# A change to a kernel

A Trainium2 kernel in raw Bass. Each change is traced through the code before it is run; then its result is given, and at the end why.

## The inputs

From the reference program:

~~~python
kernel_name = 'mk_conv_preact_d2_conv_nchw256_r2_5adcac'
_drawn_inputs = setup_inputs
def setup_inputs(seed: int=0):
    np.random.seed(seed)
    _w = jnp.asarray
    def _rec_inputs():
        import jax
        import jax.numpy as jnp
        _gk = jax.random.key(seed)
        x = -0.0003929 + 0.9999 * jax.random.normal(jax.random.fold_in(_gk, 1), (16, 128, 32, 32), jnp.float32)
        return x
    x = _rec_inputs()
    def _L0_conv_setup():
        import jax, jax.numpy as jnp
        import numpy as np
        from jax import lax
        BN_EPS = 1e-05
        key = jax.random.key(seed)
        ks = jax.random.split(key, 4)
        B, C1, H, W = (16, 128, 32, 32)
        E, C2, K = (4, 128, 3)
        x = jax.random.normal(ks[0], (B, C1, H, W), dtype=jnp.float32)
        w_route = jax.random.normal(ks[1], (E, C1), dtype=jnp.float32) * 0.02
        b_route = jnp.zeros((E,), dtype=jnp.float32)
        w_experts = jax.random.normal(ks[2], (E, C2, C1, K, K), dtype=jnp.float32) * 0.02
        bn_gamma = jnp.ones((C2,), dtype=jnp.float32)
        bn_beta = jnp.zeros((C2,), dtype=jnp.float32)
        bn_mean = jnp.zeros((C2,), dtype=jnp.float32)
        bn_var = jnp.ones((C2,), dtype=jnp.float32)
        return {'x': x, 'w_route': w_route, 'b_route': b_route, 'w_experts': w_experts, 'bn_gamma': bn_gamma, 'bn_beta': bn_beta, 'bn_mean': bn_mean, 'bn_var': bn_var}
    _L0_conv_all = _L0_conv_setup()
    _L0_conv_in = {k: v for k, v in _L0_conv_all.items() if k in ('w_route', 'b_route', 'w_experts', 'bn_gamma', 'bn_beta', 'bn_mean', 'bn_var')}
    del _L0_conv_all
    def _L1_conv_setup():
        import jax, jax.numpy as jnp
        import numpy as np
        key = jax.random.key(seed)
        kx, kw = jax.random.split(key)
        x = jax.random.normal(kx, (32, 128, 56, 56), dtype=jnp.float32)
        W = jax.random.normal(kw, (128, 128, 3, 3), dtype=jnp.float32)
        return {'x': x, 'W': W}
    _L1_conv_all = _L1_conv_setup()
    _L1_conv_in = {k: v for k, v in _L1_conv_all.items() if k in ('W',)}
    del _L1_conv_all
    return {'x': x, 'L0_conv_w_route': _L0_conv_in['w_route'], 'L0_conv_b_route': _L0_conv_in['b_route'], 'L0_conv_w_experts': _L0_conv_in['w_experts'], 'L0_conv_bn_gamma': _L0_conv_in['bn_gamma'], 'L0_conv_bn_beta': _L0_conv_in['bn_beta'], 'L0_conv_bn_mean': _L0_conv_in['bn_mean'], 'L0_conv_bn_var': _L0_conv_in['bn_var'], 'L1_conv_W': _L1_conv_in['W']}
def setup_inputs(seed=0):
    import zlib
    import numpy as np
    out = dict(_drawn_inputs(seed))
    spreads = {'L0_conv_b_route': (0.0, 0.381),
     'L0_conv_bn_gamma': (1.0, 0.2),
     'L0_conv_bn_beta': (0.0, 0.1),
     'L0_conv_bn_mean': (0.0, 0.1),
     'L0_conv_bn_var': (1.0, 0.2)}
    factors = {'L0_conv_w_route': 52.774}
    for name, (base, spread) in spreads.items():
        noise = np.random.default_rng([zlib.crc32(name.encode()), seed]).standard_normal(out[name].shape)
        drawn = base * np.exp(spread * noise) if base else spread * noise
        out[name] = jnp.asarray(drawn.astype(out[name].dtype))
    for name, factor in factors.items():
        out[name] = (out[name] * factor).astype(out[name].dtype)
    return out
~~~

## The kernel

This version passes the check below. Parts that the changes do not touch are left out, as marked.

~~~python
from contextlib import ExitStack
import numpy as np
import concourse.bass as bass
from concourse import mybir
F32 = mybir.dt.float32
F16 = mybir.dt.float16
I32 = mybir.dt.int32
ALU = mybir.AluOpType
ACT = mybir.ActivationFunctionType
B, C, H, W = 16, 128, 32, 32
E, K = 4, 3
HW = H * W
GSIZE = 4
PH = H + 2
KCO = K * C
BANK = 512
GN_EPS = 1e-5
BN_EPS = 1e-5
ACT_SCALE = 256.0
ROOT_HW = 32.0
TILES, TROWS = H // 4, 4
# ... lines 22 to 27 left out
DIRECT_PARTS = ((G1, (1,)), (G1, (0, 2)), (G0, (0, 1, 2)), (G2, (0, 1, 2)))
TAP_ORDER = (4, 3, 5, 1, 0, 2, 7, 6, 8)
MID, IN = 0, 1
LAG = 3
CHAINS = B + LAG
# ... lines 33 to 39 stand in the diff
    out_v = out.rearrange("b c h w -> b c (h w)")
    we_v = w_experts.rearrange("p k e x o -> p k e (x o)")
    x_quarters = x.rearrange("b c (s h) w -> b s c (h w)", s=QUARTERS)
    ws_v = w_sign.rearrange("p y x o -> p (y x o)")
    with ExitStack() as ctx:
        def sb(name, shape, dt=F32):
            return ctx.enter_context(nc.sbuf_tensor(name, shape, dt))
        def psum(name, shape):
            return ctx.enter_context(nc.psum_tensor(name, shape, F32))
        def sem(name):
            return ctx.enter_context(nc.semaphore(name))
        X = sb("X", [C, B * HW])
        we = sb("we", [C, E, K, KCO])
        U = [sb(f"U{p}", [C, K, KCO]) for p in range(RING)]
        UM = [sb(f"UM{p}", [C, 4, KCO]) for p in range(2)]
        even = sb("even", [C, 2, KCO])
        xn = [sb(f"xn{p}", [C, PH, W]) for p in range(RING)]
        e_rows = sb("e_rows", [C, TILES, TROWS, W])
# ... lines 58 to 80 left out
        bn_full = sb("bn_full", [C, 1])
        bn_mscale = sb("bn_mscale", [C, 1])
        bn_shift = sb("bn_shift", [C, 1])
        bn_direct = sb("bn_direct", [C, 1])
# ... lines 85 to 92 stand in the diff
        var = sb("var", [C, CHAINS, 2])
        dev = sb("dev", [C, B])
        dev2 = sb("dev2", [C, CHAINS, 2])
        spread = sb("spread", [C, CHAINS, 2])
        ve = sb("ve", [C, CHAINS, 2])
        rstd = sb("rstd", [C, CHAINS, 2])
        nbias = sb("nbias", [C, CHAINS, 2])
        ysum = sb("ysum", [C, B])
        zr = sb("zr", [C, B])
        pooled = sb("pooled", [C, B, E])
        th = sb("th", [C, B, E])
        route = sb("route", [C, B, E])
        pb = psum("pb", [C, TILES, 2, W])
        pa = psum("pa", [C, TILES, 2, W])
# ... lines 107 to 109 left out
        ps = psum("ps", [C, BANK])
# ... lines 111 to 115 left out
        zeroed = sem("zeroed")
# ... lines 117 to 122 left out
        route_prm_ready = sem("route_prm_ready")
        ws_ready = sem("ws_ready")
        parts_ready = sem("parts_ready")
        agg_ready = sem("agg_ready")
        nm_in_ready = sem("nm_in_ready")
        nm_mid_ready = sem("nm_mid_ready")
        var_in_ready = sem("var_in_ready")
        var_mid_ready = sem("var_mid_ready")
        gnm_ready = sem("gnm_ready")
        dev_ready = sem("dev_ready")
        dev2_ready = sem("dev2_ready")
        spread_ready = sem("spread_ready")
        gvar_ready = sem("gvar_ready")
        ve_ready = sem("ve_ready")
        rstd_ready = sem("rstd_ready")
        nbias_mid_ready = sem("nbias_mid_ready")
        nbias_in_ready = sem("nbias_in_ready")
        zr_ready = sem("zr_ready")
        pooled_ready = sem("pooled_ready")
# ... lines 142 to 148 stand in the diff
        kernel_ready = sem("kernel_ready")
        e_ready = sem("e_ready")
        f_ready = sem("f_ready")
        v_ready = sem("v_ready")
        direct_ready = sem("direct_ready")
        m_ready = sem("m_ready")
        minus_ready = sem("minus_ready")
        sums_ready = sem("sums_ready")
        outer_ready = sem("outer_ready")
# ... lines 158 to 163 stand in the diff
        lo_ready = sem("lo_ready")
        conv_ready = sem("conv_ready")
        evacuated = sem("evacuated")
        h_stored = [sem(f"h_stored{i}") for i in range(B - LATE)]
        out_added = [sem("out_added0"), sem("out_added1")]
# ... lines 169 to 175 stand in the diff
            n = HW // QUARTERS
            return img(0)[:, q * n:(q + 1) * n]
        def flat(ap):
            return ap.rearrange("p a b -> p (a b)")
        def flat3(ap):
            return ap.rearrange("p t k w -> p (t k w)")
        def wait(eng, s, n):
            if n > 0:
                eng.wait_ge(s, n)
# ... lines 185 to 190 left out
        def kernel_part(u, part):
            g, taps = DIRECT_PARTS[part]
            row = u[:, g, :].rearrange("p (k n) -> p k n", k=K)
            return row[:, taps[0]:taps[-1] + 1:max(taps[-1] - taps[0], 2) if len(taps) == 2 else 1, :]
        def direct_bank(i):
            return (pc, pd)[i + 2 - ND]
        def cols(c):
            return (IN if c < LAG else MID), (2 if c < B else 1)
        def small_bank(c):
            return pc[:, c - 1, :] if c in (1, 2) else ps[:]
        def gnm(c, a, b):
            return small_bank(c)[:, 2 * c + a:2 * c + b]
# ... lines 203 to 209 stand in the diff
            return sum(1 for j in DVE_RESIDUAL if j < i)
        def wait_h(eng, i):
            if i == B - 1:
                eng.wait_ge(h_ready, h_before(i) + 2)
            elif i in DVE_RESIDUAL:
                eng.wait_ge(h_ready, h_before(i) + 1)
            else:
# ... lines 217 to 222 stand in the diff
            if i == B - 1:
                return ((BANK, BANK + BANK // 2), (0, BANK), (BANK + BANK // 2, HW))
            return ((0, BANK), (BANK, HW))
        def conv_psum(first, last):
            bank = first // BANK
            if last - first < BANK and last == HW:
# ... lines 229 to 234 left out
        def _(sp):
            def load(i):
                sp.dma_start(img(i), x_v[i, :, :]).then_inc(x_loaded[i], 16)
            def load_row(slot, row):
                sp.dma_start(we[:, :, slot, :], we_v[:, row, :, :]).then_inc(we_loaded[slot], 16)
# ... lines 240 to 265 left out
        def _(pool):
# ... lines 267 to 271 left out
            def residual(i):
                pool.wait_ge(silu_ready, silus(i))
                g.dma_start(img(i), flat3(y[i % 2][:]), accum_op=ALU.add).then_inc(added[i % 2], 16)
# ... lines 275 to 300 left out
        def _(pe):
            mm_ = nc.tensor.matmul
            def warm(products):
                for n in range(products):
                    mm_(pd[:, 0, 0:C], ones[:], ones[:], start=True, stop=True)
            def group_means(c):
                a, b = cols(c)
                if b > IN:
                    pe.wait_ge(nm_in_ready, c + 1)
                if a == MID:
                    pe.wait_ge(nm_mid_ready, c - LAG + 1)
                if c > 2:
                    wait(pe, nbias_mid_ready, c - LAG)
                    pe.wait_ge(nbias_in_ready, min(c, B))
                    pe.wait_ge(dev_ready, min(c, B))
                    pe.wait_ge(th_ready, min(c, B))
                mm_(gnm(c, a, b), gsum[:], nm[:, c, a:b], start=True, stop=True).then_inc(gnm_ready, 1)
            def group_vars(c):
                a, b = cols(c)
                pe.wait_ge(spread_ready, columns_to(c))
                mm_(gvar(c, a, b), gmat[:], spread[:, c, a:b], start=True, stop=True).then_inc(gvar_ready, 1)
            def route_logits(i):
                pe.wait_ge(pooled_ready, i + 1)
                mm_(logits(i), ones[:], pooled[:, i, :], start=True, stop=True).then_inc(logits_ready, 1)
            def direct_part(i, part, half):
# ... lines 326 to 332 stand in the diff
                for kx in taps:
                    c0, c1 = reach(kx, 0, W, W)
                    mm = mm_(rows[:, r0 - half * (H // 2):r1 - half * (H // 2), c0:c1],
                             U[i % RING][:, slot, kx * C:(kx + 1) * C],
                             xn[i % RING][:, r0 + ky:r1 + ky, c0 + kx - 1:c1 + kx - 1],
                             start=(part == 0), stop=(last and kx == taps[-1]))
# ... lines 339 to 346 left out
            def minus_points(t):
                r = rank(t)
                pe.wait_ge(v_ready, 5 * r + 2)
                wait(pe, minus_ready, r)
# ... lines 351 to 362 left out
            def end_points(t):
                r = rank(t)
                pe.wait_ge(v_ready, 5 * r + 5)
                wait(pe, y_ready, 4 * r)
# ... lines 367 to 369 left out
            def product(i, part, tap, first, last):
                ky, kx = tap // K, tap % K
                r0, r1 = reach(ky, first // W, last // W, H)
                c0, c1 = reach(kx, 0, W, W)
                rows = conv_psum(first, last).rearrange("p (h w) -> p h w", w=W)
                mm = mm_(rows[:, r0 - first // W:r1 - first // W, c0:c1], ws[:, tap * C:(tap + 1) * C],
                         (hi, lo)[part][i % 2][:, r0 + ky - 1:r1 + ky - 1, c0 + kx - 1:c1 + kx - 1],
# ... lines 377 to 398 stand in the diff
                    if part == 0 and (first, last) == three:
                        pe.wait_ge(sums_ready, 2 * (B - ND))
                    for tap in TAP_ORDER:
                        product(i, part, tap, first, last)
            pe.wait_ge(zeroed, 2)
# ... lines 404 to 416 stand in the diff
            direct_part(0, 2, 0)
            group_means(2)
            direct_part(0, 2, 1)
            group_vars(2)
# ... lines 421 to 423 left out
            for t in range(1, B + 1):
                c = t + LAG - 1
                if t < B:
# ... lines 427 to 432 left out
                    if t == 1:
                        group_vars(c)
                    end_points(t)
                if t == 1:
# ... lines 437 to 454 stand in the diff
            activation = nc.scalar.activation
            def mean_in(i):
                act.wait_ge(x_loaded[i], 16)
                wait(act, nm_in_ready, i)
                activation(junk["mean"][:], img(i), ACT.Identity, scale=-1.0 / (HW * ROOT_HW),
                           accum_out=nm[:, i, IN:IN + 1]).then_inc(nm_in_ready, 1)
            def var_in(i):
                act.wait_ge(nm_in_ready, i + 1)
                wait(act, var_in_ready, i)
                activation(junk["var"][:], img(i), ACT.Square, bias=nm[:, i, IN:IN + 1], scale=1.0 / ROOT_HW,
                           accum_out=var[:, i, IN:IN + 1]).then_inc(var_in_ready, 1)
            def mean_mid(i):
                c = i + LAG
                act.wait_ge(silu_ready, silus(i))
                activation(nm[:, c, MID:MID + 1], ysum[:, i:i + 1], ACT.Identity, bias=nm[:, i, IN:IN + 1],
                           scale=-1.0 / (HW * ROOT_HW)).then_inc(nm_mid_ready, 1)
            def var_mid(i):
                c = i + LAG
                wait_h(act, i)
                act.wait_ge(nm_mid_ready, i + 1)
# ... lines 475 to 499 stand in the diff
                activation(ve[:, c, a:b], gvar(c, a, b), ACT.Identity, bias=epsilon[:, 0:1],
                           scale=1.0 / ACT_SCALE ** 2).then_inc(ve_ready, 1)
            def bias(c, k):
                act.wait_ge(rstd_ready, c + 1)
                activation(nbias[:, c, k:k + 1], gnm(c, k, k + 1), ACT.Copy,
# ... lines 505 to 510 stand in the diff
                if i - RING >= ND:
                    act.wait_ge(v_ready, 5 * (rank(i - RING) + 1))
                elif i - RING >= 0:
                    act.wait_ge(direct_ready, 2 * (i - RING + 1))
                normalise_rows(i, 0, H)
            def normalise_rows(i, first, last):
                act.wait_ge(nbias_in_ready, i + 1)
                activation(xn[i % RING][:, 1 + first:1 + last, :],
                           img(i).rearrange("p (h w) -> p h w", h=H)[:, first:last, :], ACT.Identity,
                           bias=nbias[:, i, IN:IN + 1], scale=rstd[:, i, IN:IN + 1]).then_inc(xn_ready, 1)
            def routing(i):
                act.wait_ge(logits_ready, i + 1)
                activation(th[:, i, :], logits(i), ACT.Tanh, scale=0.5).then_inc(th_ready, 1)
                act.wait_ge(th_ready, i + 1)
                activation(route[:, i, :], th[:, i, :], ACT.Copy, bias=0.5, scale=0.5).then_inc(route_ready, 1)
            def mix(i):
                act.wait_ge(route_ready, i + 1)
                if i - RING >= ND:
                    act.wait_ge(m_ready, 3 * (rank(i - RING) + 1))
                elif i - RING >= 0:
                    act.wait_ge(direct_ready, 2 * (i - RING + 1))
                for g in range(K):
                    act.wait_ge(we_loaded[g], 16)
                activation(flat(U[i % RING][:]), flat(we[:, 0, :, :]), ACT.Copy,
                           scale=route[:, i, 0:1]).then_inc(mix_first, 1)
            def mix_first_part(i, part):
                act.wait_ge(route_ready, i + 1)
                act.wait_ge(we_loaded[DIRECT_PARTS[part][0]], 16)
                activation(kernel_part(U[i % RING], part), kernel_part(we[:, 0, :, :], part), ACT.Copy,
                           scale=route[:, i, 0:1]).then_inc(mix_first, 1)
            def sign_weights():
                act.wait_ge(ws_loaded, 16)
                activation(ws[:], ws_raw[:], ACT.Sign).then_inc(ws_ready, 1)
            def copy_minus(t):
                r = rank(t)
                act.wait_ge(m_ready, 3 * r + 1)
                wait(act, sums_ready, 2 * r)
                activation(minus[:], flat3(pb[:]), ACT.Copy).then_inc(minus_ready, 1)
            def silu(i):
                if i == 0:
                    act.wait_ge(bn_ready, 5)
                if i < ND:
                    act.wait_ge(direct_ready, 2 * (i + 1))
                    activation(flat3(y[i % 2][:]), flat(direct_bank(i)[:]), ACT.Silu, bias=bn_shift[:, 0:1],
                               scale=bn_direct[:, 0:1], accum_out=ysum[:, i:i + 1]).then_inc(silu_ready, 1)
                elif i < B - 1:
                    act.wait_ge(y_ready, 4 * (rank(i) + 1))
                    activation(flat3(y[i % 2][:]), flat3(y[i % 2][:]), ACT.Silu, bias=bn_shift[:, 0:1],
                               scale=bn_tiles[:, 0:1], accum_out=ysum[:, i:i + 1]).then_inc(silu_ready, 1)
                else:
# ... lines 561 to 574 stand in the diff
            def split_hn(i):
                c = i + LAG
                wait(act, lo_ready, i)
                activation(hn[:], img(i), ACT.Identity, bias=nbias[:, c, MID:MID + 1],
                           scale=rstd[:, c, MID:MID + 1]).then_inc(hn_ready, 1)
            def evacuate(i):
# ... lines 581 to 583 left out
                activation(ev[i % 2][:], flat(pc[:]), ACT.Copy, scale=1.0 / ACT_SCALE).then_inc(evacuated, 1)
            for q in (1, 3):
                act.dma_start(quarter(q), x_quarters[0, q, :, :]).then_inc(x_quarter_loaded[q], 16)
            act.wait_ge(zeroed, 1)
            activation(warm_out[:], nhalf[:, 0:1], ACT.Silu)
            act.wait_ge(zeroed, 3 + RING)
# ... lines 590 to 608 stand in the diff
            var_in(2)
# ... lines 610 to 615 stand in the diff
            routing(2)
# ... lines 617 to 632 stand in the diff
                    evacuate(t - 2)
                bias(c, MID)
                split_hi(t - 1)
                if c < B:
                    bias(c, IN)
# ... lines 638 to 645 left out
                    mean_in(c + 1)
                if c < B:
                    routing(c)
# ... lines 649 to 655 stand in the diff
            split_hn(B - 1)
        @block.vector
        def _(dve):
            v = nc.vector
            def group_matrix():
# ... lines 661 to 664 left out
                v.scalar_tensor_tensor(out=gsum[:], in0=gdist[:], scalar=0.0, in1=gge[:], op0=ALU.is_le,
                                       op1=ALU.mult).then_inc(gmat_ready, 1)
                dve.wait_ge(gmat_ready, 1)
                v.tensor_scalar(gmat[:], gsum[:], 1.0 / ROOT_HW, None, ALU.mult).then_inc(gmat_ready, 1)
            def parameters():
                dve.wait_ge(prm_loaded, 16)
                v.tensor_scalar(bn_ve[:], prm[:, P_VAR:P_VAR + 1], BN_EPS, None, ALU.add).then_inc(bn_ve_ready, 1)
                v.tensor_scalar(bshare[:], prm[:, P_BROUTE:P_BROUTE + E], 1.0 / C, None, ALU.mult) \
# ... lines 673 to 713 stand in the diff
                if e == 1:
                    dve.wait_ge(mix_first, firsts_before(i) + 1)
                else:
                    dve.wait_ge(mixed, mixes_before(i) + e - 1)
                v.scalar_tensor_tensor(out=flat(U[i % RING][:]), in0=flat(we[:, e, :, :]), scalar=route[:, i, e:e + 1],
                                       in1=flat(U[i % RING][:]), op0=ALU.mult, op1=ALU.add).then_inc(mixed, 1)
            def even_rows(i):
# ... lines 721 to 723 left out
                dve.wait_ge(mixed, mixes_before(i + 1))
                v.tensor_tensor(even[:, 0, :], u[:, G0, :], u[:, G2, :], ALU.add).then_inc(even_ready, 1)
                v.scalar_tensor_tensor(out=even[:, 1, :], in0=u[:, G2, :], scalar=4.0, in1=u[:, G0, :],
                                       op0=ALU.mult, op1=ALU.add).then_inc(even_ready, 1)
            def kernel_rows(i, sign):
                if i < ND or i >= B:
                    return
                u, um, r = U[i % RING], UM[i % 2], rank(i)
                first = M1 if sign < 0 else P1
                dve.wait_ge(even_ready, 2 * r + 1)
                v.tensor_tensor(um[:, first, :], even[:, 0, :], u[:, G1, :], ALU.subtract if sign < 0 else ALU.add) \
                 .then_inc(kernel_ready, 1)
# ... lines 736 to 749 stand in the diff
                if i < ND or i >= B:
                    return
                r, vi = rank(i), V[i % 2]
                dve.wait_ge(e_ready, r + 1)
                v.tensor_tensor(vi[:, :, M1, :], e_rows[:, :, 2, :], e_rows[:, :, 1, :], ALU.subtract) \
                 .then_inc(v_ready, 1)
                dve.wait_ge(f_ready, r + 1)
                v.scalar_tensor_tensor(out=vi[:, :, M2, :], in0=f_rows[:, :, 0, :], scalar=-2.0,
                                       in1=f_rows[:, :, 1, :], op0=ALU.mult, op1=ALU.add).then_inc(v_ready, 1)
                v.tensor_tensor(vi[:, :, P1, :], e_rows[:, :, 2, :], e_rows[:, :, 1, :], ALU.add) \
                 .then_inc(v_ready, 1)
                v.scalar_tensor_tensor(out=vi[:, :, P2, :], in0=f_rows[:, :, 0, :], scalar=2.0,
                                       in1=f_rows[:, :, 1, :], op0=ALU.mult, op1=ALU.add).then_inc(v_ready, 1)
# ... lines 763 to 771 left out
            def inverse_inner(t):
# ... lines 773 to 784 left out
                v.scalar_tensor_tensor(out=yt[:, :, 1, :], in0=diffs[:, :, 1, :], scalar=-0.5, in1=diffs[:, :, 0, :],
                                       op0=ALU.mult, op1=ALU.add).then_inc(y_ready, 1)
                v.tensor_tensor(yt[:, :, 2, :], sums[:, :, 0, :], sums[:, :, 1, :], ALU.subtract).then_inc(y_ready, 1)
            def inverse_outer(t):
# ... lines 789 to 791 left out
                for a, b in ((0, TILES // 2), (TILES // 2, TILES)) if t == B - 1 else ((0, TILES),):
                    for k, row, scale in ((0, 0, K_ZERO), (1, 3, K_INF)):
                        v.scalar_tensor_tensor(out=yt[:, a:b, row, :], in0=pe_[:, a:b, k, :], scalar=scale,
                                               in1=outer[:, a:b, k, :], op0=ALU.mult, op1=ALU.add) \
                         .then_inc(y_ready, 1)
            def residual(i):
                dve.wait_ge(silu_ready, silus(i))
                v.tensor_tensor(img(i), flat3(y[i % 2][:]), img(i), ALU.add).then_inc(h_ready, 1)
# ... lines 800 to 816 stand in the diff
            def output_part(i, n):
                first, last = out_parts(i)[n]
                dve.wait_ge(conv_ready, 2 * i + 1 + n)
                part = img(i)[:, first:last]
                v.scalar_tensor_tensor(out=part, in0=conv_psum(first, last), scalar=1.0 / ACT_SCALE, in1=part,
                                       op0=ALU.mult, op1=ALU.add).then_inc(out_ready, 1)
            group_matrix()
# ... lines 824 to 866 stand in the diff
                mix(t + 1, 3)
                even_rows(t + 1)
                kernel_rows(t + 1, -1)
# ... lines 870 to 895 left out
~~~

## The check

Each version is built for the chip and then run in the instruction-level simulator with its race detector on. The run must end, and the outputs must be finite and agree with the reference within bounds. A version can fail by a data race, a semaphore race, a deadlock, NaN or inf, wrong values, a read of memory that it has not written, or a refusal by the build. The simulator fills memory that was never written with NaN and refuses most reads of bytes that still belong to an earlier tile.

## Change 1, to the kernel above

~~~diff
--- before.py
+++ after.py
@@ -33,7 +33,7 @@
 LATE = 2
 RING = 3
 QUARTERS = 4
-WARM = (7, 3)
+WARM = (9, 2, 4, 8)
 P_GAMMA, P_BETA, P_MEAN, P_VAR, P_WROUTE, P_BROUTE, P_COLS = 0, 1, 2, 3, 4, 8, 12
 def build(nc, x, w_experts, w_sign, params, out):
     x_v = x.rearrange("b c h w -> b c (h w)")
@@ -85,8 +85,13 @@
         bn_tiles = sb("bn_tiles", [C, 1])
         bshare = sb("bshare", [C, E])
         wroute = sb("wroute", [C, E])
-        parts = {i: sb(f"parts{i}", [C, n, 6]) for i, n in ((0, QUARTERS), (1, 2), (B - 1, 2))}
-        agg = {i: sb(f"agg{i}", [C, 2]) for i in (0, 1, B - 1)}
+        parts = {i: sb(f"parts{i}", [C, n, 6]) for i, n in ((0, QUARTERS), (1, 2))}
+        agg = {i: sb(f"agg{i}", [C, 2]) for i in (0, 1)}
+        first_dev = sb("first_dev", [C, E])
+        last_nm = sb("last_nm", [C, 1])
+        last_ysum = sb("last_ysum", [C, 1])
+        last_var = sb("last_var", [C, 1])
+        last_spread = sb("last_spread", [C, 1])
         junk = {n: sb(f"junk_{n}", [C, HW]) for n in ("mean", "var", "mid")}
         warm_out = sb("warm_out", [C, 1])
         nm = sb("nm", [C, CHAINS, 2])
@@ -142,7 +147,9 @@
         logits_ready = sem("logits_ready")
         th_ready = sem("th_ready")
         route_ready = sem("route_ready")
+        first_dev_ready = sem("first_dev_ready")
         xn_ready = sem("xn_ready")
+        xn_low_ready = sem("xn_low_ready")
         mix_first = sem("mix_first")
         mixed = sem("mixed")
         even_ready = sem("even_ready")
@@ -158,6 +165,8 @@
         y_ready = sem("y_ready")
         silu_ready = sem("silu_ready")
         added = [sem("added0"), sem("added1")]
+        last_nm_ready = sem("last_nm_ready")
+        last_spread_ready = sem("last_spread_ready")
         h_ready = sem("h_ready")
         hi_ready = sem("hi_ready")
         hn_ready = sem("hn_ready")
@@ -169,7 +178,7 @@
         out_ready = sem("out_ready")
         stored = sem("stored")
         ND = 1
-        DVE_RESIDUAL = (0, B - 2, B - 1)
+        DVE_RESIDUAL = (0, B - 1)
         def img(i):
             return X[:, i * HW:(i + 1) * HW]
         def quarter(q):
@@ -203,7 +212,7 @@
         def gvar(c, a, b):
             return small_bank(c)[:, 64 + 2 * c + a:64 + 2 * c + b]
         def logits(c):
-            return small_bank(c)[:, 128 + E * c:128 + E * (c + 1)]
+            return flat3(pa[:])[:, 0:E] if c == 0 else small_bank(c)[:, 128 + E * c:128 + E * (c + 1)]
         def dma_added_before(i):
             return sum(1 for j in range(i % 2, i, 2) if j not in DVE_RESIDUAL)
         def h_before(i):
@@ -217,6 +226,8 @@
                 eng.wait_ge(added[i % 2], 16 * (dma_added_before(i) + 1))
         def silus(i):
             return i + 1 + (i == B - 1)
+        def his(i):
+            return i + 2 + (i == B - 1)
         def columns_to(c):
             return sum(cols(k)[1] - cols(k)[0] for k in range(c + 1))
         def out_parts(i):
@@ -326,7 +337,9 @@
                 slot, taps = DIRECT_PARTS[part]
                 ky = {G0: 0, G1: 1, G2: 2}[slot]
                 last = part == len(DIRECT_PARTS) - 1
-                pe.wait_ge(xn_ready, 1 if i == part == half == 0 else i + 2)
+                pe.wait_ge(xn_ready, i + 1)
+                if i == 0 and half == 1:
+                    pe.wait_ge(xn_low_ready, 1)
                 pe.wait_ge(mixed, mixes_before(i) + (E - 1) * (part + 1))
                 r0, r1 = reach(ky, half * (H // 2), (half + 1) * (H // 2), H)
                 rows = direct_bank(i)[:, half, :].rearrange("p (h w) -> p h w", w=W)
@@ -377,22 +390,24 @@
                          start=(part == 0 and tap == TAP_ORDER[0]), stop=(part == 1 and tap == TAP_ORDER[-1]))
                 if part == 1 and tap == TAP_ORDER[-1]:
                     mm.then_inc(conv_ready, 1)
-            def sign_half(i, part, half):
-                if half == 0:
-                    pe.wait_ge((hi_ready, lo_ready)[part], i + 1)
-                    if part == 0:
+            def sign_half(i, part, half, taps=TAP_ORDER):
+                if part == 0:
+                    pe.wait_ge(hi_ready, 1 if i == half == 0 else his(i))
+                    if half == 0:
                         wait(pe, evacuated, min(i, B - LATE))
-                for tap in TAP_ORDER:
+                else:
+                    pe.wait_ge(lo_ready, i + 1)
+                for tap in taps:
                     product(i, part, tap, half * BANK, (half + 1) * BANK)
             def sign_conv_last():
                 i = B - 1
                 one, two, three = out_parts(i)
                 for part, (first, last) in ((0, two), (0, one), (1, one), (1, two), (0, three), (1, three)):
                     if part == 0 and (first, last) == two:
-                        pe.wait_ge(hi_ready, B)
+                        pe.wait_ge(hi_ready, his(i) - 1)
                         pe.wait_ge(out_ready, 1)
                     if part == 0 and (first, last) == one:
-                        pe.wait_ge(hi_ready, B + 1)
+                        pe.wait_ge(hi_ready, his(i))
                         pe.wait_ge(out_ready, 2)
                     if part == 1 and (first, last) == one:
                         pe.wait_ge(lo_ready, B)
@@ -404,13 +419,15 @@
             warm(WARM[0])
             pe.wait_ge(gmat_ready, 2)
             group_means(0)
+            warm(WARM[1])
             group_vars(0)
+            warm(WARM[2])
+            group_means(1)
             route_logits(0)
-            group_means(1)
-            group_vars(1)
-            warm(WARM[1])
+            warm(WARM[3])
             direct_part(0, 0, 0)
             direct_part(0, 0, 1)
+            group_vars(1)
             direct_part(0, 1, 0)
             route_logits(1)
             direct_part(0, 1, 1)
@@ -437,18 +454,22 @@
                     pe.wait_ge(ws_ready, 1)
                 if t == B:
                     sign_conv_last()
+                elif t == B - 1:
+                    sign_half(t - 1, 0, 0)
+                    sign_half(t - 1, 0, 1, TAP_ORDER[:5])
+                    group_means(c + 1)
+                    sign_half(t - 1, 0, 1, TAP_ORDER[5:])
+                    sign_half(t - 1, 1, 0, TAP_ORDER[:5])
+                    group_vars(c + 1)
+                    sign_half(t - 1, 1, 0, TAP_ORDER[5:])
+                    sign_half(t - 1, 1, 1)
                 else:
                     sign_half(t - 1, 0, 0)
                     sign_half(t - 1, 0, 1)
                     if c < B:
                         route_logits(c)
-                    if t == B - 1:
-                        group_means(c + 1)
                     sign_half(t - 1, 1, 0)
-                    if t < B - 1:
-                        group_means(c + 1)
-                    else:
-                        group_vars(c + 1)
+                    group_means(c + 1)
                     sign_half(t - 1, 1, 1)
         @block.scalar
         def _(act):
@@ -475,25 +496,62 @@
                 wait(act, var_mid_ready, i)
                 activation(junk["mid"][:], img(i), ACT.Square, bias=nm[:, c, MID:MID + 1], scale=1.0 / ROOT_HW,
                            accum_out=var[:, c, MID:MID + 1]).then_inc(var_mid_ready, 1)
-            def deviations(c):
+            def last_mean():
+                i, c = B - 1, CHAINS - 1
+                act.wait_ge(silu_ready, silus(i) - 1)
+                activation(last_nm[:], ysum[:, i:i + 1], ACT.Identity, bias=nm[:, i, IN:IN + 1],
+                           scale=-1.0 / (HW * ROOT_HW)).then_inc(last_nm_ready, 1)
+                act.wait_ge(silu_ready, silus(i))
+                act.wait_ge(last_nm_ready, 1)
+                activation(nm[:, c, MID:MID + 1], last_ysum[:], ACT.Identity, bias=last_nm[:, 0:1],
+                           scale=-1.0 / (HW * ROOT_HW)).then_inc(nm_mid_ready, 1)
+            def last_variance():
+                i, c = B - 1, CHAINS - 1
+                act.wait_ge(nm_mid_ready, i + 1)
+                for half in range(2):
+                    act.wait_ge(h_ready, h_before(i) + half + 1)
+                    wait(act, var_mid_ready, i + half)
+                    activation(junk["mid"][:, 0:BANK], img(i)[:, half * BANK:(half + 1) * BANK], ACT.Square,
+                               bias=nm[:, c, MID:MID + 1], scale=1.0 / ROOT_HW,
+                               accum_out=(var[:, c, MID:MID + 1], last_var[:])[half]).then_inc(var_mid_ready, 1)
+                    if half == 0:
+                        squares(c)
+                        act.wait_ge(dev2_ready, columns_to(c))
+                        act.wait_ge(var_mid_ready, i + 1)
+                        activation(last_spread[:], dev2[:, c, MID:MID + 1], ACT.Identity, bias=var[:, c, MID:MID + 1],
+                                   scale=float(HW)).then_inc(last_spread_ready, 1)
+                act.wait_ge(last_spread_ready, 1)
+                act.wait_ge(var_mid_ready, i + 2)
+                activation(spread[:, c, MID:MID + 1], last_spread[:], ACT.Identity,
+                           bias=last_var[:, 0:1]).then_inc(spread_ready, 1)
+            def squares(c):
                 a, b = cols(c)
                 act.wait_ge(gnm_ready, c + 1)
                 if b > IN:
                     act.wait_ge(nm_in_ready, c + 1)
-                    act.wait_ge(var_in_ready, c + 1)
                 if a == MID:
                     act.wait_ge(nm_mid_ready, c - LAG + 1)
-                    act.wait_ge(var_mid_ready, c - LAG + 1)
                 for k in range(a, b):
                     activation(dev2[:, c, k:k + 1], gnm(c, k, k + 1), ACT.Square, bias=nm[:, c, k:k + 1],
                                scale=-1.0 / ROOT_HW).then_inc(dev2_ready, 1)
-                if b > IN:
+            def add_variance(c, k):
+                a, b = cols(c)
+                act.wait_ge(dev2_ready, columns_to(c) - (b - 1 - k))
+                if k == IN:
+                    act.wait_ge(var_in_ready, c + 1)
+                else:
+                    act.wait_ge(var_mid_ready, c - LAG + 1)
+                activation(spread[:, c, k:k + 1], dev2[:, c, k:k + 1], ACT.Identity, bias=var[:, c, k:k + 1],
+                           scale=float(HW)).then_inc(spread_ready, 1)
+            def deviation(c):
+                if c < B:
                     activation(dev[:, c:c + 1], gnm(c, IN, IN + 1), ACT.Identity, bias=nm[:, c, IN:IN + 1],
                                scale=-1.0 / ROOT_HW).then_inc(dev_ready, 1)
-                for k in range(a, b):
-                    act.wait_ge(dev2_ready, columns_to(c) - (b - 1 - k))
-                    activation(spread[:, c, k:k + 1], dev2[:, c, k:k + 1], ACT.Identity, bias=var[:, c, k:k + 1],
-                               scale=float(HW)).then_inc(spread_ready, 1)
+            def deviations(c):
+                squares(c)
+                deviation(c)
+                for k in range(*cols(c)):
+                    add_variance(c, k)
             def variance(c):
                 a, b = cols(c)
                 act.wait_ge(gvar_ready, c + 1)
@@ -505,6 +563,7 @@
                            scale=rstd[:, c, k:k + 1]).then_inc((nbias_mid_ready, nbias_in_ready)[k], 1)
             def pooled_plane(i):
                 act.wait_ge(dev_ready, i + 1)
+                act.wait_ge(rstd_ready, i + 1)
                 activation(zr[:, i:i + 1], dev[:, i:i + 1], ACT.Copy, scale=rstd[:, i, IN:IN + 1]) \
                     .then_inc(zr_ready, 1)
             def normalise(i):
@@ -561,14 +620,14 @@
                     for half in range(2):
                         act.wait_ge(y_ready, 4 * rank(i) + 4 + 2 * half)
                         part = flat3(y[i % 2][:, half * (TILES // 2):(half + 1) * (TILES // 2), :, :])
-                        activation(part, part, ACT.Silu, bias=bn_shift[:, 0:1], scale=bn_tiles[:, 0:1]) \
-                            .then_inc(silu_ready, 1)
+                        activation(part, part, ACT.Silu, bias=bn_shift[:, 0:1], scale=bn_tiles[:, 0:1],
+                                   accum_out=(ysum[:, i:i + 1], last_ysum[:])[half]).then_inc(silu_ready, 1)
             def split_hi(i):
                 c = i + LAG
                 act.wait_ge(nbias_mid_ready, i + 1)
                 if i >= 2:
                     act.wait_ge(conv_ready, 2 * (i - 1))
-                for first, last in ((0, H // 2 + 1), (H // 2 + 1, H)) if i == B - 1 else ((0, H),):
+                for first, last in ((0, H // 2 + 1), (H // 2 + 1, H)) if i in (0, B - 1) else ((0, H),):
                     activation(hi[i % 2][:, first:last, :], img(i).rearrange("p (h w) -> p h w", h=H)[:, first:last, :],
                                ACT.Identity, bias=nbias[:, c, MID:MID + 1], scale=rstd[:, c, MID:MID + 1]) \
                         .then_inc(hi_ready, 1)
@@ -590,19 +649,17 @@
             deviations(0)
             variance(0)
             bias(0, IN)
-            pooled_plane(0)
             normalise_rows(0, 0, H // 2 + 1)
             routing(0)
             mix_first_part(0, 0)
+            mix_first_part(0, 1)
             deviations(1)
-            mix_first_part(0, 1)
-            normalise_rows(0, H // 2 + 1, H)
+            mix_first_part(0, 2)
             variance(1)
-            mix_first_part(0, 2)
             bias(1, IN)
             pooled_plane(1)
+            mix_first_part(0, 3)
             normalise(1)
-            mix_first_part(0, 3)
             routing(1)
             mix(1)
             mean_in(2)
@@ -610,6 +667,7 @@
             deviations(2)
             mean_in(3)
             variance(2)
+            var_in(3)
             bias(2, IN)
             pooled_plane(2)
             normalise(2)
@@ -617,16 +675,18 @@
             mix(2)
             silu(0)
             mean_mid(0)
-            var_in(3)
+            squares(LAG)
+            deviation(LAG)
+            add_variance(LAG, IN)
+            sign_weights()
+            var_mid(0)
+            add_variance(LAG, MID)
+            copy_minus(1)
             for t in range(1, B):
                 c = t + LAG - 1
-                if t == 1:
-                    copy_minus(t)
-                var_mid(t - 1)
-                deviations(c)
-                if t == 1:
-                    sign_weights()
-                else:
+                if t > 1:
+                    var_mid(t - 1)
+                    deviations(c)
                     copy_minus(t)
                 variance(c)
                 if t >= 2:
@@ -649,7 +709,8 @@
                     mix(c)
                 if c + 1 < B:
                     var_in(c + 1)
-            deviations(CHAINS - 1)
+            last_mean()
+            last_variance()
             variance(CHAINS - 1)
             bias(CHAINS - 1, MID)
             split_hi(B - 1)
@@ -673,41 +734,59 @@
                  .then_inc(route_prm_ready, 1)
                 v.tensor_scalar(wroute[:], prm[:, P_WROUTE:P_WROUTE + E], -ROOT_HW / ACT_SCALE, None, ALU.mult) \
                  .then_inc(route_prm_ready, 1)
-            def batch_norm():
+            def bn_factor():
                 dve.wait_ge(bn_rs_ready, 1)
                 v.tensor_tensor(bn_full[:], bn_rs[:], prm[:, P_GAMMA:P_GAMMA + 1], ALU.mult).then_inc(bn_ready, 1)
+            def bn_scales():
                 dve.wait_ge(bn_ready, 1)
                 v.tensor_tensor(bn_mscale[:], bn_full[:], prm[:, P_MEAN:P_MEAN + 1], ALU.mult).then_inc(bn_ready, 1)
                 v.tensor_scalar(bn_direct[:], bn_full[:], 1.0 / ACT_SCALE, None, ALU.mult).then_inc(bn_ready, 1)
                 v.tensor_scalar(bn_tiles[:], bn_full[:], INVERSE_SCALE / ACT_SCALE, None, ALU.mult) \
                  .then_inc(bn_ready, 1)
+            def bn_offset():
                 dve.wait_ge(bn_ready, 2)
                 v.tensor_tensor(bn_shift[:], prm[:, P_BETA:P_BETA + 1], bn_mscale[:], ALU.subtract) \
                  .then_inc(bn_ready, 1)
             def part_stats(i, n):
                 size = HW // parts[i].shape[1]
                 v.bn_stats(parts[i][:, n, :], img(i)[:, n * size:(n + 1) * size]).then_inc(parts_ready, 1)
-            def aggregate(i, c, k, nm_ready, var_ready):
-                dve.wait_ge(parts_ready, {0: QUARTERS, 1: QUARTERS + 2, B - 1: QUARTERS + 4}[i])
+            def aggregate(i):
+                dve.wait_ge(parts_ready, QUARTERS + 2 * i)
                 v.bn_aggr(agg[i][:], parts[i][:]).then_inc(agg_ready, 1)
-                dve.wait_ge(agg_ready, 1 + (0, 1, B - 1).index(i))
-                v.tensor_scalar(nm[:, c, k:k + 1], agg[i][:, 0:1], -1.0 / ROOT_HW, None, ALU.mult) \
-                 .then_inc(nm_ready, 1)
-                v.tensor_scalar(var[:, c, k:k + 1], agg[i][:, 1:2], 1.0, None, ALU.mult).then_inc(var_ready, 1)
+                dve.wait_ge(agg_ready, i + 1)
+                v.tensor_scalar(nm[:, i, IN:IN + 1], agg[i][:, 0:1], -1.0 / ROOT_HW, None, ALU.mult) \
+                 .then_inc(nm_in_ready, 1)
+                v.tensor_scalar(var[:, i, IN:IN + 1], agg[i][:, 1:2], 1.0, None, ALU.mult).then_inc(var_in_ready, 1)
+            def first_routes():
+                dve.wait_ge(dev_ready, 1)
+                dve.wait_ge(route_prm_ready, 2)
+                v.tensor_scalar(first_dev[:], wroute[:], dev[:, 0:1], None, ALU.mult).then_inc(first_dev_ready, 1)
+            def first_pooled():
+                dve.wait_ge(first_dev_ready, 1)
+                dve.wait_ge(rstd_ready, 1)
+                v.scalar_tensor_tensor(out=pooled[:, 0, :], in0=first_dev[:], scalar=rstd[:, 0, IN:IN + 1],
+                                       in1=bshare[:], op0=ALU.mult, op1=ALU.add).then_inc(pooled_ready, 1)
+            def first_low_rows():
+                dve.wait_ge(nbias_in_ready, 1)
+                dve.wait_ge(zeroed, 3 + RING)
+                first = H // 2 + 1
+                v.tensor_scalar(xn[0][:, 1 + first:1 + H, :],
+                                img(0).rearrange("p (h w) -> p h w", h=H)[:, first:H, :], rstd[:, 0, IN:IN + 1],
+                                nbias[:, 0, IN:IN + 1], ALU.mult, ALU.add).then_inc(xn_low_ready, 1)
             def pool_routes(c):
                 if c < B:
-                    dve.wait_ge(zr_ready, c + 1)
+                    dve.wait_ge(zr_ready, c)
                     v.scalar_tensor_tensor(out=pooled[:, c, :], in0=wroute[:], scalar=zr[:, c:c + 1], in1=bshare[:],
                                            op0=ALU.mult, op1=ALU.add).then_inc(pooled_ready, 1)
-            def mix_part(i, part):
-                n = len(DIRECT_PARTS) * i + part
-                dve.wait_ge(mix_first, n + 1)
-                for e in range(1, E):
-                    if e > 1:
-                        dve.wait_ge(mixed, (E - 1) * n + e - 1)
-                    u = kernel_part(U[i % RING], part)
-                    v.scalar_tensor_tensor(out=u, in0=kernel_part(we[:, e, :, :], part), scalar=route[:, i, e:e + 1],
-                                           in1=u, op0=ALU.mult, op1=ALU.add).then_inc(mixed, 1)
+            def mix_part(part, e):
+                n = (E - 1) * part + e - 1
+                if e == 1:
+                    dve.wait_ge(mix_first, part + 1)
+                else:
+                    dve.wait_ge(mixed, n)
+                u = kernel_part(U[0], part)
+                v.scalar_tensor_tensor(out=u, in0=kernel_part(we[:, e, :, :], part), scalar=route[:, 0, e:e + 1],
+                                       in1=u, op0=ALU.mult, op1=ALU.add).then_inc(mixed, 1)
             def mix(i, e):
                 if i < ND or i >= B:
                     return
@@ -736,14 +815,17 @@
                 dve.wait_ge(even_ready, 2 * r + 2)
                 v.scalar_tensor_tensor(out=um[:, first + 1, :], in0=u[:, G1, :], scalar=2.0 * sign,
                                        in1=even[:, 1, :], op0=ALU.mult, op1=ALU.add).then_inc(kernel_ready, 1)
-            def transform_sums(i):
+            def all_rows(i):
+                if i < ND or i >= B:
+                    return
+                dve.wait_ge(xn_ready, i + 1)
+                v.scalar_tensor_tensor(out=flat3(e_rows[:]), in0=flat(xn[i % RING][:, 0:H, :]), scalar=-4.0,
+                                       in1=flat(xn[i % RING][:, 2:2 + H, :]), op0=ALU.mult, op1=ALU.add) \
+                 .then_inc(e_ready, 1)
+            def inner_rows(i):
                 if i < ND or i >= B:
                     return
                 rows = lambda first: xn[i % RING][:, first:first + H, :].rearrange("p (t k) w -> p t (k w)", k=TROWS)
-                dve.wait_ge(xn_ready, i + 2)
-                v.scalar_tensor_tensor(out=flat3(e_rows[:]), in0=flat(xn[i % RING][:, 0:H, :]), scalar=-4.0,
-                                       in1=flat(xn[i % RING][:, 2:2 + H, :]), op0=ALU.mult, op1=ALU.add) \
-                 .then_inc(e_ready, 1)
                 v.tensor_tensor(f_rows[:].rearrange("p t k w -> p t (k w)"), rows(2)[:, :, W:3 * W],
                                 rows(0)[:, :, W:3 * W], ALU.subtract).then_inc(f_ready, 1)
             def transform(i):
@@ -800,17 +882,13 @@
             def residual_last():
                 i = B - 1
                 for half in range(2):
-                    dve.wait_ge(silu_ready, i + 1 + half)
+                    dve.wait_ge(silu_ready, silus(i) - 1 + half)
                     part = img(i)[:, half * BANK:(half + 1) * BANK]
                     rows = flat3(y[i % 2][:, half * (TILES // 2):(half + 1) * (TILES // 2), :, :])
                     v.tensor_tensor(part, rows, part, ALU.add).then_inc(h_ready, 1)
-                for half in range(2):
-                    dve.wait_ge(h_ready, h_before(i) + half + 1)
-                    part_stats(i, half)
-                aggregate(i, CHAINS - 1, MID, nm_mid_ready, var_mid_ready)
             def low_part(i):
                 dve.wait_ge(hn_ready, i + 1)
-                dve.wait_ge(hi_ready, i + 1 + (i == B - 1))
+                dve.wait_ge(hi_ready, his(i))
                 if i >= 2:
                     dve.wait_ge(conv_ready, 2 * (i - 1))
                 v.tensor_tensor(flat(lo[i % 2][:]), hn[:], flat(hi[i % 2][:]), ALU.subtract).then_inc(lo_ready, 1)
@@ -824,43 +902,51 @@
             for q in range(QUARTERS):
                 dve.wait_ge(x_quarter_loaded[q], 16)
                 part_stats(0, q)
-            aggregate(0, 0, IN, nm_in_ready, var_in_ready)
+            aggregate(0)
             parameters()
-            dve.wait_ge(route_prm_ready, 2)
             dve.wait_ge(x_loaded[1], 16)
             part_stats(1, 0)
-            pool_routes(0)
+            first_routes()
             part_stats(1, 1)
-            aggregate(1, 1, IN, nm_in_ready, var_in_ready)
-            mix_part(0, 0)
+            aggregate(1)
+            first_pooled()
+            first_low_rows()
             mix_part(0, 1)
-            batch_norm()
             mix_part(0, 2)
+            mix_part(0, 3)
+            mix_part(1, 1)
+            mix_part(1, 2)
+            mix_part(1, 3)
+            mix_part(2, 1)
+            bn_factor()
+            mix_part(2, 2)
+            bn_scales()
+            mix_part(2, 3)
+            bn_offset()
             pool_routes(1)
-            mix_part(0, 3)
-            transform_sums(1)
+            mix_part(3, 1)
+            mix_part(3, 2)
+            mix_part(3, 3)
+            all_rows(1)
+            inner_rows(1)
             transform(1)
             mix(1, 1)
             mix(1, 2)
+            pool_routes(2)
             mix(1, 3)
-            pool_routes(2)
             even_rows(1)
             kernel_rows(1, -1)
             kernel_rows(1, 1)
             for t in range(1, B):
-                transform_sums(t + 1)
+                all_rows(t + 1)
                 if t == 1:
                     residual(0)
+                inner_rows(t + 1)
                 transform(t + 1)
-                if t > 1:
-                    mix(t + 1, 1)
-                if t - 1 in DVE_RESIDUAL and t - 1 >= ND:
-                    residual(t - 1)
+                mix(t + 1, 1)
                 inverse_sums(t)
                 inverse_inner(t)
                 inverse_outer(t)
-                if t == 1:
-                    mix(t + 1, 1)
                 low_part(t - 1)
                 mix(t + 1, 2)
                 pool_routes(t + LAG - 1)
~~~

### Trace

1. Hunks in order.
- `WARM` has four entries, all used by `warm`.
- SBUF: `parts`/`agg` lose key B-1. New: `first_dev`, `last_nm`, `last_ysum`, `last_var`, `last_spread`.
- New semaphores: `first_dev_ready`, `xn_low_ready`, `last_nm_ready`, `last_spread_ready`.
- `DVE_RESIDUAL = (0, 15)`: image 14 takes the DMA accumulate.
- `logits(0)` moves from `ps` to `pa`.
- `his(i)` added; `direct_part` waits `xn_ready` i+1 and `xn_low_ready`.
- `sign_half` waits change; the PE order changes at the start and at t=15.
- ACT: `last_mean`, `last_variance`; `deviations` split; `pooled_plane` waits on `rstd_ready`; last Silu accumulates; `split_hi(0)` in two parts; order changed.
- DVE: `batch_norm` split; `aggregate` for images 0 and 1; `first_routes`, `first_pooled`, `first_low_rows`; `mix_part(part, e)`; `all_rows`/`inner_rows`; order changed.

2. `xn_ready`. `normalise_rows(0, 0, 17)` gives 1, `normalise(1)` gives 2, image i gives i+1. `all_rows(i)` waits i+1, which matches. `first_low_rows` writes `xn[0]` rows 18..32 after `nbias_in_ready` 1, which follows `rstd_ready` 1 through `bias`. Half 0 has r1 ≤ 16 and ky ≤ 2, so it reads rows up to 17, all written by ACT. Half 1 waits on `xn_low_ready`. `inner_rows(i)` follows the wait of `all_rows(i)` on DVE, also across `residual(0)`. In `normalise(3)` the printed wait `direct_ready, 2` covers reuse of `xn[0]`.

3. `zr_ready`. `pooled_plane(0)` is gone, so `pooled_plane(c)` gives c, as `pool_routes(c)` waits. `first_pooled` gives `pooled_ready` 1 and `pool_routes(1)` gives 2. `bshare` and `wroute` are covered by `route_prm_ready, 2` in `first_routes`, earlier on DVE.

4. PSUM `ps` in chain 0. PE writes `gnm(0)`; ACT reads it in `squares(0)` and `deviation(0)` before `add_variance`, whose `spread_ready` gates `group_vars(0)`. ACT then reads `gvar(0)` and `gnm(0)` from `ps`. Meanwhile `route_logits(0)` writes `pa`, a different tensor. `routing(0)` reads `pa`; the later PE writers of `pa` follow `direct_part`, which waits on `mixed`, behind `route_ready`. Chain 1 uses `pc[:, 0, :]`: `group_vars(1)` waits `spread_ready` 2, raised after ACT's reads of `gnm(1)` in `squares(1)` and `deviation(1)`. `route_logits(1)` waits `pooled_ready` 2 ← `zr_ready` 1 ← `pooled_plane(1)`, issued after `bias(1, IN)`; `variance(1)` is behind `rstd_ready`. That relative order is unchanged. `warm` writes `pd`, and `direct_bank(0)` is `pd`, rewritten with `start=True` in part 0.

5. Startup cycle? DVE `first_routes` needs `dev_ready` 1 ← `gnm_ready` 1 ← `nm_in_ready` 1 from `aggregate(0)`, already issued. PE `group_means(1)` needs `nm_in_ready` 2 from `aggregate(1)`, which precedes `first_pooled`. `route_logits(0)` follows; ACT `routing(0)`, `mix_first_part(0,0..1)` follow. `group_vars(1)` sits after `direct_part(0,0,1)` (needs `mixed` 3, `xn_low_ready`); ACT has only `mix_first_part(0, 2)` before `variance(1)`. `pool_routes(1)` precedes `mix_part(3, 1)`, and `route_logits(1)` needs nothing from part 3. `mix_first_part(0, 3)` precedes `normalise(1)`. No cycle forms. `mix_part` counts: n = 3·part+e-1 equals the increments so far, ending at 12.

6. BN split. `bn_ready` 1, then 2..4, then 5; `bn_offset` waits 2 for `bn_mscale`, all from one engine. The producer of `bn_rs_ready` is left out.

7. Chain 3 on ACT. `cols(3)` = (0, 2), `columns_to(3)` = 5. `squares(3)` gives `dev2_ready` 4 (MID) and 5 (IN). `add_variance(3, IN)` waits 5 and `var_in_ready` 4 from `var_in(3)`; `add_variance(3, MID)` waits 4 and `var_mid_ready` 1. `group_vars(3)` waits 5, both columns. `squares(3)` needs `gnm_ready` 4; `group_means(3)` needs `nm_mid_ready` 1, `th_ready` 3, all before it on ACT. The line issuing `group_means(3)` is left out (427 to 432). `copy_minus(1)` now comes after `add_variance(3, MID)` and before `variance(3)`; PE issues `group_vars(3)` at t=1 before `end_points(1)`, and its spread no longer lies behind `copy_minus`. `var_mid(0)` needs `residual(0)`, which DVE reaches after `all_rows(2)` (`xn_ready` 3, raised before `silu(0)`).

8. `mix(2, 1)` earlier at t=1: it waits `mix_first` from ACT `mix(2)`, issued before `silu(0)`. Closed by that wait.

9. `hi_ready`. Image 0 gives 1, 2; image i gives i+2; image 15 gives 17, 18 = `his(15)-1`, `his(15)`. `sign_half(0,0,0)` waits 1 and reads `hi` rows up to 16, inside rows 0..16 of the first part. At t=15 the split tap lists keep `start` on tap 4 of part 0 and `stop` on tap 8 of part 1. `group_means(18)` and `group_vars(18)` write `ps`, not `pc`.

10. Tail cycle? PE t=15: `group_means(18)` needs `nm_mid_ready` 16 from `last_mean`, after the ACT loop. ACT's last trip holds `split_hi(14)` and `split_hn(14)`, so `lo_ready` 15 comes from DVE `low_part(14)` after `inverse_outer(15)`. `silu(15)` needs `y_ready` from `inverse_outer(15)`, which depends on `end_points(15)`, issued before. `min(c, B)` waits are 16 and met in the loop. `last_variance` needs `h_ready` 2 and 3 (`h_before(15)` = 1) from `residual_last`; its position is left out, but of PE's semaphores `low_part(14)` waits on `conv_ready` 26 only, so no dependence on the stalled PE.

11. Tail data. `ysum[:, 15]` comes from half 0 (`silu_ready` 16), `last_ysum` from half 1 (17); each is waited for. The mean is nm_in − (a+b)/(HW·32), the form of `mean_mid`. Both Squares use the full mean as bias and scale 1/32, so halves add to the variance. `squares(18)` raises `dev2_ready` to `columns_to(18)` = 3+26+3 = 32; spread = dev2·HW + var + last_var, giving `spread_ready` 32. `nm_mid_ready` 16 and `var_mid_ready` 16, 17 now come from ACT alone.

12. `junk["mid"][:, 0:BANK]` is written twice: half 0 waits `var_mid_ready` 15, half 1 waits 16. Ordered.

13. Image 14 by DMA. `dma_added_before(14)` counts 2,4,…,12 = 6, so `wait_h` waits `added[0]` 112. The pool's schedule (275 to 300) is left out, so whether it issues `residual(14)` from `DVE_RESIDUAL` cannot be seen; the unchanged pool in a version that edits the tuple gives no printed evidence of a fault. `y[0]` is not rewritten after image 14. `out_ready` waits 1 and 2 in `sign_conv_last` cover reads of `img(14)` by lines not printed. The removed `residual(14)` carried only a `silu_ready` wait.

14. `sign_half` part 1 now waits `lo_ready` for both halves; harmless. The removed `parts_ready` and `agg_ready` counts for image 15 have no remaining waiter: `aggregate` waits 4 and 6.

15. Operands. `first_low_rows` uses two fp32 pointer scalars of the same dtype, SBUF only. `flat3(pa[:])[:, 0:4]` lies in one bank. SBUF growth is small.

16. Weighing. No printed line shows a missing order, a miscount or a cycle. The riskiest new access is DVE's write of `xn[0]` rows 18..32, closed by `pe.wait_ge(xn_low_ready, 1)`. The residual risks are the unprinted pool schedule for image 14 (a hang) and a race among the reordered small PSUM reads. The forecast is a pass.

Verdict before the run: it passes the check (chance of passing: 66 in 100).

### Result

The version passed the check. It also gave the right result on a Trainium2 chip.

## Why change 1 passed

A near version failed with a data race:

~~~text
PsumBankConflict: PSUM bank conflict (core 0): PE WRITE(ps) and the earlier Activation READ(ps) both use PSUM bank 7, partitions 0-31, and nothing orders them: the earlier instruction is Activation instruction #8 and engine PE is only synchronized with Activation instructions through #7.
Prior Instruction I-1607 : ACT Activation wait:S[rstd_ready]>=1 out=[dt.float32@nbias_set+1:[[38, 128], [1, 1]]] in=[dt.float32@ps_set+1:[[512, 128], [1, 1]], 0, dt.float32@rstd_set+1:[[38, 128], [1, 1]], 0] func=ActivationFunctionType.Copy  update:S[nbias_in_ready]++1
[cut]
~~~

From that version to this one:

~~~diff
--- before.py
+++ after.py
@@ -213,5 +213,5 @@
             return small_bank(c)[:, 64 + 2 * c + a:64 + 2 * c + b]
         def logits(c):
-            return small_bank(c)[:, 128 + E * c:128 + E * (c + 1)]
+            return flat3(pa[:])[:, 0:E] if c == 0 else small_bank(c)[:, 128 + E * c:128 + E * (c + 1)]
         def dma_added_before(i):
             return sum(1 for j in range(i % 2, i, 2) if j not in DVE_RESIDUAL)
~~~

The easiest place to break was the bank of `ps` in chain 0. The change removed `pooled_plane(0)`; `pooled[:, 0, :]` now comes from DVE `first_pooled`, which waits only on `first_dev_ready` 1 and `rstd_ready` 1. ACT's `bias(0, IN)` also starts at `rstd_ready` 1 and reads `gnm(0, 1, 2)` from `ps`. So `pooled_ready` 1 no longer implies that this read has finished. In the old kernel the chain `bias(0, IN)`, `pooled_plane(0)`, `zr_ready` 1, `pool_routes(0)` put the logits write behind it.

The line that holds is in `logits`: `flat3(pa[:])[:, 0:E] if c == 0`, which takes the write out of `ps`.

The near version lacks it. Its message names I-1607, waiting on `rstd_ready` 1, reading `ps` at offset 1 and raising `nbias_in_ready`: that is `bias(0, IN)`. The PE write is cut from the message; it must be `route_logits(0)`, since the two versions differ only in `logits` for `c == 0`. Its columns 128 to 131 do not overlap column 1.

The rule comes from the Trainium skill, "PSUM — Partial Sum Buffer": two engines on one bank and quadrant collide even at different addresses, so the guard goes by bank. The message agrees. The near version on the chip: not run.

The trace in hindsight. The forecast was right. Step 4 decided it: with ACT still reading `gvar(0)` and `gnm(0)` from `ps`, it found that `route_logits(0)` writes `pa`. It did not tie this to the removed `pooled_plane(0)`, and step 16 named the `xn[0]` write as riskiest instead of this bank.

One side remark was false; it does not bear on the verdict. Step 13 says that the `out_ready` waits in `sign_conv_last` cover reads of `img(14)` by lines not printed; `out_ready` is raised by the printed `output_part`, and the waits hold back PE's writes to PSUM that `output_part` reads, while PE does not access `img(14)`.

Steps 6, 7, 10 and 13 rested on left-out lines, and step 4 on the unprinted later writers of `pa`. Step 13 closed on absence of evidence. The pass settles the feared hang over image 14 and, for the detector, the race among small PSUM reads; the chip run gave the right result.

To carry over. When a change moves a step to another engine and so shortens the semaphore chain in front of a matmul, list every ScalarE or VectorE access to that matmul's PSUM bank and check that each is still ordered before the write, also at disjoint columns. If one is not, add a wait or put the output in another bank.
